# A change to a kernel

A Trainium2 kernel in raw Bass. Each change is traced through the code before it is run; then its result is given, and at the end why.

## The inputs

The reference program's inputs, by name, type and shape:

~~~text
x: float32 [4, 256, 256]
ctx_512: float32 [4, 256, 64]
g_xattn: float32 [1]
g_ffn: float32 [1]
L0_xattn_W_k: float32 [64, 64]
L0_xattn_b_k: float32 [64]
L0_xattn_ln_gamma: float32 [256]
L0_xattn_ln_beta: float32 [256]
L0_ffn_gate_w: float32 [256, 8]
L0_ffn_gate_b: float32 [8]
L0_ffn_w1: float32 [8, 256, 1024]
L0_ffn_b1: float32 [8, 1024]
L0_ffn_w2: float32 [8, 1024, 256]
L0_ffn_b2: float32 [8, 256]
~~~

## The kernel

This version passes the check below. Parts that the changes do not touch are left out, as marked.

~~~python
from contextlib import ExitStack
import concourse.bass as bass
from concourse import mybir
ALU = mybir.AluOpType
ACT = mybir.ActivationFunctionType
F32 = mybir.dt.float32
F16 = mybir.dt.float16
BF16 = mybir.dt.bfloat16
I32 = mybir.dt.int32
U32 = mybir.dt.uint32
P = 128
X_SCALE = 2.0 ** 10
W_SCALE = 2.0 ** 10
H_SCALE = 2.0 ** 6
B2_SCALE = 2.0 ** 6
COMB_SCALE = 2.0 ** 12
LN_EPS = 1e-5
SIM_EPS = 1e-6
def gated_block(nc, x, ctx_kv, g_xattn, g_ffn, w_k, b_k, ln_gamma, ln_beta,
                gate_w, gate_b, w1, b1, w2, b2, out):
    B, S, D = x.shape
    C = ctx_kv.shape[2]
    E, _, F = w1.shape
    N = B * S
    TT = N // P
    HB = S // P
    DC = D // P
    FC = F // P
    KTOP = 2
    JT = N // P
    PAD = 4 * P
    T3 = P // 2
    RW = D + E
    STG = 3
    CH = DC * F
    assert DC * F == FC * D and S == D and HB == 2 and DC == 2 and FC == 8 and E == 8
    xn_rows = nc.dram_tensor("xn_rows", (N + PAD, RW), F32).ap()
    es = ExitStack()
    with es:
        def sb(name, shape, dt):
            return es.enter_context(nc.sbuf_tensor(name, shape, dt))
        def sem(name):
            return es.enter_context(nc.semaphore(name))
        bank = [es.enter_context(nc.psum_tensor(f"bank{i}", [P, 512], F32)) for i in range(8)]
        whi = sb("whi", [P, E, 2, CH], F16)
        wlo = sb("wlo", [P, E, 2, CH], F16)
# ... lines 47 to 77 left out
        ident = sb("ident", [P, P], F32)
        before = sb("before", [P, P], BF16)
# ... lines 80 to 109 left out
        rmask = sb("rmask", [P, TT, KTOP, E], F32)
# ... lines 111 to 132 left out
        xg3 = ctx_sb[:, :, :].rearrange("p a b -> p (a b)")[:, 0:RW]
        wcol = sb("wcol", [P, 3, 2], F32)
        wcol3 = sb("wcol3", [P, 2], F32)
        xhi = [sb("xhi", [P, DC, 2 * P], F16), sim[:, 1, 1, :].bitcast(F16).rearrange("p (c t) -> p c t", c=DC)]
        xlo = [sb("xlo", [P, DC, 2 * P], F16),
               ctx_sb[:, :, :].rearrange("p a b -> p (a b)")[:, RW:RW + D].bitcast(F16).rearrange(
                   "p (c t) -> p c t", c=DC)]
        x3h = neggamma[:, 0:T3].bitcast(F16).rearrange("p (c t) -> p c t", c=DC)
        x3l = neggamma[:, P:P + T3].bitcast(F16).rearrange("p (c t) -> p c t", c=DC)
        x3hi = neggamma[:, 0:P].bitcast(F16).rearrange("p (c t) -> p c t", c=DC)
        x3lo = neggamma[:, P:2 * P].bitcast(F16).rearrange("p (c t) -> p c t", c=DC)
        hact = shared[:, :].rearrange("p (s r t) -> p s r t", s=2, r=2)
        h3act = shared[:, :].rearrange("p (s f t) -> p s f t", s=2, f=FC // 2)
        def halves_of(buf, w):
            flat = buf.bitcast(F16).rearrange("p a b -> p (a b)")
            return flat.rearrange("p (f t) -> p f t", f=FC)
        hhi = [halves_of(buf[:, 0:4, :], 2 * P) for buf in (xn, xs)]
        hlo = [halves_of(buf[:, 4:8, :], 2 * P) for buf in (xn, xs)]
        h3hi = x2T[:, :, :, :].rearrange("p h c t -> p (h c t)").bitcast(F16).rearrange("p (f t) -> p f t", f=FC)
        h3lo = halves_of(kv[:, :, :], P)
        atrow = shared[:, :].bitcast(F16).rearrange("p (t r) -> p t r", t=TT * KTOP)
        atcol = kv[:, :, :].rearrange("p a b -> p (a b)").bitcast(F16).rearrange("p (t c) -> p t c", t=TT * KTOP)
        mean_of = x2T[:, 0, 0, :]
        pT = [xn[:, HB * b:HB * b + HB, :].rearrange("p a b -> p (a b)") for b in range(B)]
        combT = kvT_all[0:3 * E, 0:N // 2].bitcast(F16)
        ysb = [sim[:, 0, :, :]] * (E - 1) + [stage[:, 0, 0:2 * D].rearrange("p (t d) -> p t d", t=2)]
        ysb3 = [sim[:, 1, 0, :], negbeta[:, :]]
        x_in = [sem(f"x_in{b}") for b in range(B)]
        ctx_in = [sem("ctx_in_first"), sem("ctx_in_second")]
        wk_in = sem("wk_in")
        ones_ok = sem("ones_ok")
        small_in = sem("small_in")
        pads_out = sem("pads_out")
        w_in = [[sem(f"w_in{i}_{q}") for q in range(4)] for i in range(STG)]
        b1_in = sem("b1_in")
        consts = sem("consts")
        mean_of_ok = sem("mean_of_ok")
        cneg_ok = sem("cneg_ok")
        ident_ok = sem("ident_ok")
        ones_col = sem("ones_col")
        ebase_ok = sem("ebase_ok")
        wk_t = sem("wk_t")
        wkT_ok = sem("wkT_ok")
        gate_in = sem("gate_in")
        gwb_mm = sem("gwb_mm")
        b1_ok = sem("b1_ok")
# ... lines 179 to 233 left out
        res_out = sem("res_out")
        hi_ok = sem("hi_ok")
        lo_ok = sem("lo_ok")
        tiles_ok = sem("tiles_ok")
        meta_ok = sem("meta_ok")
        xg_in = [sem("xg_in_even"), sem("xg_in_odd")]
        xg_t = sem("xg_t")
        xhi_ok = sem("xhi_ok")
        xlo_ok = sem("xlo_ok")
        gathers_sent = sem("gathers_sent")
        xg3_in = sem("xg3_in")
        xg3_t = sem("xg3_t")
        x3hi_ok = sem("x3hi_ok")
        x3lo_ok = sem("x3lo_ok")
        h_mm = sem("h_mm")
        act_ok = sem("act_ok")
        hhi_ok = sem("hhi_ok")
        hsplit_ok = sem("hsplit_ok")
        y_mm = sem("y_mm")
        y_ok = sem("y_ok")
        added = sem("added")
        h3_mm = sem("h3_mm")
        act3_ok = sem("act3_ok")
        hhi3_ok = sem("hhi3_ok")
        hsplit3_ok = sem("hsplit3_ok")
        y3_mm = sem("y3_mm")
        y3_ok = sem("y3_ok")
        added3 = sem("added3")
        added_last = sem("added_last")
        upper_ok = sem("upper_ok")
        gidx_ok = sem("gidx_ok")
        trial_in = sem("trial_in")
        more_idx = sem("more_idx")
        more_in = sem("more_in")
        more_t = sem("more_t")
        more_xhi = sem("more_xhi")
        more_xlo = sem("more_xlo")
        more_h = sem("more_h")
        more_act = sem("more_act")
        more_hhi = sem("more_hhi")
        more_split = sem("more_split")
        more_y = sem("more_y")
        more_ysb = sem("more_ysb")
        more_added = sem("more_added")
        more_done = sem("more_done")
        NSMALL = 4
        NCONST = 6
        NW = 2 * E
        GROUPS = [range(0, TT // 2), range(TT // 2, TT)]
        EARLY = 3
        PEEL = 2
        BIAS_BANK = [0, 1, 2, 7]
        ORDER = [0] + [n for e in range(1, E) for n in (2 * e, 2 * e - 1)] + [2 * E - 1]
        def w_dram(n):
            e, which = divmod(n, 2)
            src = w2 if which else w1
            return src[e].rearrange("(c p) n -> p c n", p=P)
        def w_stage(i):
            return stage[:, i % STG, :]
        def splits_due(e):
            return [(i, half) for i in range(max(EARLY, 2 * e + 2), min(NW, 2 * e + 4)) for half in range(2)]
        def lows_due(e):
            return [] if e == 0 else splits_due(0) + splits_due(1) if e == 1 else splits_due(e)
        def split_of(n):
            return 2 * ORDER.index(n) + 2
        block = es.enter_context(nc.Block())
        TOP = N // T3 + 2
        def tile_counts(eng):
            return [eng.value_load(packed[0:1, i:i + 1], min_val=0, max_val=sum(TOP << (5 * k) for k in range(E // 2)))
                    for i in range(2)]
        def more_tiles(eng, counts):
            beyond = sum(24 << (5 * i) for i in range(E // 2))
            return eng.snap((counts[0] & beyond) + (counts[1] & beyond), min_val=0, max_val=2 * beyond)
        def units_of(eng, counts, e):
            return eng.snap((counts[e // 4] >> (5 * (e % 4))) & 31, min_val=2, max_val=TOP)
        def has_third(eng, counts, e):
            return units_of(eng, counts, e) > 2 * P // T3 + 2
        def tiles_of(eng, counts, e):
            return eng.snap((units_of(eng, counts, e) + 1) >> 1, min_val=0, max_val=JT + 1)
        @block.sync
        def _(sp):
            sp.dma_start(xs[:, 0:HB, :], x[0].rearrange("(h p) d -> p h d", p=P)).then_inc(x_in[0], 16)
            sp.dma_start(wkT[C:C + 1, :], b_k.unsqueeze(0)).then_inc(wk_in, 16)
            def load_x(b):
                sp.dma_start(xs[:, HB * b:HB * b + HB, :],
                             x[b].rearrange("(h p) d -> p h d", p=P)).then_inc(x_in[b], 16)
# ... lines 320 to 328 left out
            def load_weights(i):
                n = ORDER[i]
                for q in range(4):
                    if i >= STG:
                        sp.wait_ge(hi_ok, 2 * (i - STG) + q // 2 + 1)
                        sp.wait_ge(lo_ok, 2 * (i - STG) + q // 2 + 1)
                    r = slice(q * CH // 4, (q + 1) * CH // 4)
                    if n % 2 == 0:
# ... lines 337 to 350 left out
            def store_rows(b):
                sp.wait_ge(xn2_ok, HB * (b + 1))
                sp.dma_start(xn_rows[b * S:b * S + S, 0:D].rearrange("(h p) d -> p h d", p=P),
                             xn[:, HB * b:HB * b + HB, :]).then_inc(rows_out, 16)
            def store_weights(k):
                t = GROUPS[k]
                sp.wait_ge(comb_ok, k + 1)
                sp.dma_start(xn_rows[t[0] * P:(t[-1] + 1) * P, D:RW].rearrange("(h p) e -> p h e", p=P),
                             comb[:, t[0]:t[-1] + 1, :]).then_inc(comb_out, 16)
# ... lines 360 to 375 left out
            for n in range(STG + 1, NW):
                load_weights(n)
            sp.wait_ge(added, 32 * E)
        @block.scalar
        def _(act):
            def load_ctx(i):
                act.dma_start(ctx_sb[:, 2 * HB * i:2 * HB * (i + 1), 0:C],
                              ctx_kv[2 * i:2 * i + 2].rearrange("b (h p) c -> p (b h) c", p=P)).then_inc(ctx_in[i], 16)
# ... lines 384 to 389 left out
            def wkT_copy():
                act.wait_ge(wk_t, 1)
                nc.scalar.copy(wkT[0:C, :], bank[2][0:C, 0:C]).then_inc(wkT_ok, 1)
            def ctxT_copy(b):
                act.wait_ge(cneg_ok, 1 + b // 2)
                o = b % 2 * S
                nc.scalar.activation(ctxT[:, b * S:b * S + S], bank[6 + b // 2][0:C + 1, o:o + S], ACT.Identity,
                                     bias=cneg[:, b:b + 1], scale=1.0).then_inc(ctxT_ok, 1)
            def keys_copy(b):
                act.wait_ge(kv_mm, b + 1)
                nc.scalar.copy(kv[:, HB * b:HB * b + HB, :].rearrange("p t c -> p (t c)"),
                               bank[2][:, 0:HB * C]).then_inc(kv_ok, 1)
                nc.scalar.copy(kvT[:, b * S:b * S + S], bank[2][0:C, S:2 * S]).then_inc(kvT_ok, 1)
            def pT_copy(b):
                act.wait_ge(p_t, b + 1)
                nc.scalar.copy(pT[b], bank[0][:, :]).then_inc(pT_even, 1)
            def outT_copy(b):
                act.wait_ge(out_mm, b + 1)
                if b >= 2:
                    act.wait_ge(sim_mm, HB * (b - 1))
                nc.scalar.mul(outT[:, b % 2, :], bank[1][0:C, 0:S], float(D) ** -0.5).then_inc(outT_ok, 1)
            def squares(b):
                for h in range(HB):
                    i = HB * b + h
                    act.wait_ge(sim_mm, i + 1)
                    nc.scalar.activation(xn[:, i, :], bank[4 + b % 2 * 2 + h][:, 0:S], ACT.Square,
                                         accum_out=ssq[:, i:i + 1]).then_inc(sq_ok, 1)
            def exponentials(b):
                for h in range(HB):
                    i = HB * b + h
                    act.wait_ge(aff_ok, i + 1)
                    nc.scalar.activation(sim[:, b % 2, h, :], sim[:, b % 2, h, :], ACT.Exp,
                                         bias=negmax[:, i:i + 1], scale=-1.0,
                                         accum_out=esum[:, i:i + 1]).then_inc(exp_ok, 1)
            def squares_of_rows(b):
                act.wait_ge(mneg_ok, 1)
                for i in range(HB * b, HB * b + HB):
                    act.wait_ge(x2_ok, i + 1)
                    nc.scalar.activation(xn[:, i, :], xs[:, i, :], ACT.Square, bias=mneg[:, 2, i:i + 1], scale=1.0,
                                         accum_out=ssq2[:, i:i + 1]).then_inc(sq2_ok, 1)
            def normed(b):
                act.wait_ge(shift_ok, b + 1)
                for i in range(HB * b, HB * b + HB):
                    nc.scalar.activation(xn[:, i, :], xs[:, i, :], ACT.Identity, bias=shift[:, i:i + 1],
                                         scale=rstd[:, 2, i:i + 1]).then_inc(xn2_ok, 1)
            def x2T_copy(b):
                act.wait_ge(x2_t, b + 1)
                if b >= 1:
                    act.wait_ge(lg_mm, b)
                nc.scalar.copy(x2T[:, :, :, :].rearrange("p h c s -> p (h c s)"), bank[0][:, :]).then_inc(x2T_ok, 1)
            def second_exp(k):
                t = slice(GROUPS[k][0], GROUPS[k][-1] + 1)
                act.wait_ge(dif_ok, k + 1)
                nc.scalar.activation(e2[:, t], dif[:, t], ACT.Exp).then_inc(e2_ok, 1)
            def high_part(i, half):
                e, which = divmod(ORDER[i], 2)
                for q in range(2 * half, 2 * half + 2):
                    act.wait_ge(w_in[i % STG][q], 16 * (i // STG + 1))
                r = slice(half * CH // 2, (half + 1) * CH // 2)
                nc.scalar.activation(whi[:, e, which, r], w_stage(i)[:, r], ACT.Copy,
                                     scale=W_SCALE).then_inc(hi_ok, 1)
            wkT_copy()
            ctxT_copy(0)
# ... lines 453 to 490 left out
            for half in range(2):
                act.wait_ge(comb_t, half + 1)
                nc.scalar.copy(combT[:, half * 4 * P:(half + 1) * 4 * P], bank[half][0:3 * E, :]).then_inc(combT_ok, 1)
            nc.scalar.preload_act_table(ACT.Gelu_apprx_tanh)
            for i in range(1, EARLY):
# ... lines 496 to 498 left out
            def token_high(e):
                act.wait_ge(xg_t, e + 1)
                nc.scalar.activation(xhi[e % 2].rearrange("p c t -> p (c t)"), bank[6][:, :], ACT.Copy,
                                     scale=X_SCALE).then_inc(xhi_ok, 1)
            def third_high(e):
                act.wait_ge(xg3_t, e + 1)
                nc.scalar.activation(x3h[:, :, :].rearrange("p c t -> p (c t)"), bank[7][:, 0:DC * T3], ACT.Copy,
                                     scale=X_SCALE).then_inc(x3hi_ok, 1)
            def gelu(e, f, dst, src):
                return nc.scalar.activation(dst, src, ACT.Gelu_apprx_tanh, bias=b1_sb[:, e * FC + f:e * FC + f + 1],
                                            scale=1.0 / (X_SCALE * W_SCALE))
            def gelus(e):
                for q in range(FC // 2):
                    if q == 2 and e + 1 < E:
                        token_high(e + 1)
                    act.wait_ge(h_mm, 4 * e + q + 1)
                    if q >= 2:
                        act.wait_ge(hsplit_ok, 4 * e + q - 1)
                    elif e >= 1:
                        act.wait_ge(hsplit_ok, 4 * e - 1 + q)
                        if e >= 2:
                            act.wait_ge(hsplit3_ok, 2 * (e - 2) + 1 + q)
                    for r in range(2):
                        gelu(e, 2 * q + r, hact[:, q % 2, r, :], bank[q][:, r * 2 * P:(r + 1) * 2 * P]).then_inc(act_ok, 1)
            def rows_back(e):
                for t in range(2):
                    act.wait_ge(y_mm, 2 * e + t + 1)
                    if e == E - 1:
                        act.wait_ge(lo_ok, 2 * NW)
                    elif e >= 1:
                        act.wait_ge(added, 32 * e)
                    nc.scalar.activation(ysb[e][:, t, :], bank[4 + t][:, 0:D], ACT.Copy,
                                         scale=wcol[:, e % 3, t:t + 1]).then_inc(y_ok, 1)
            def third_gelus(e):
                for f in range(FC):
                    if f % 2 == 0:
                        act.wait_ge(h3_mm, 4 * e + f // 2 + 1)
                    if f % 4 == 0:
                        act.wait_ge(hsplit_ok, 4 * min(e + 1, E - 1) + 3 + f // 4)
                    gelu(e, f, h3act[:, f // 4, f % 4, 0:T3],
                         bank[f // 2][:, f % 2 * T3:f % 2 * T3 + T3]).then_inc(act3_ok, 1)
            def third_rows_back(e):
                act.wait_ge(y3_mm, e + 1)
                if e >= 2:
                    act.wait_ge(added3, 16 * (e - 1))
                nc.scalar.activation(ysb3[e % 2][0:T3, :], bank[4][0:T3, 0:D], ACT.Copy,
                                     scale=wcol3[0:T3, e % 2:e % 2 + 1]).then_inc(y3_ok, 1)
            def second_half(e):
                with act.If(has_third(act, counts, e)):
                    third_gelus(e)
                with act.Else():
                    act.sem_inc(act3_ok, FC)
                rows_back(e)
                with act.If(has_third(act, counts, e)):
                    third_rows_back(e)
                with act.Else():
                    act.sem_inc(y3_ok, 1)
            def another_tile(e):
                g = act.snap(tile, min_val=0, max_val=E * JT)
                act.wait_ge(more_t, g + 1)
                nc.scalar.activation(x3hi[:, :, :].rearrange("p c t -> p (c t)"), bank[7][:, 0:D], ACT.Copy,
                                     scale=X_SCALE).then_inc(more_xhi, 1)
                for q in range(FC // 2):
                    act.wait_ge(more_h, g * 4 + q + 1)
                    if q >= 2:
                        act.wait_ge(more_split, g * 4 + q - 1)
                    for r in range(2):
                        gelu(e, 2 * q + r, hact[:, q % 2, r, 0:P], bank[q][:, r * P:r * P + P]).then_inc(more_act, 1)
                act.wait_ge(more_y, g + 1)
                nc.scalar.activation(ysb3[0], bank[4][:, 0:D], ACT.Copy, scale=xg3[:, D + e:D + e + 1]).then_inc(more_ysb, 1)
                act.reg_add(tile, tile, 1)
            token_high(0)
            act.wait_ge(tiles_ok, 1)
            counts = tile_counts(act)
            for e in range(E):
# ... lines 574 to 582 left out
            second_half(E - 1)
            act.wait_ge(hsplit3_ok, 2 * E)
            tile = act.alloc_register("act_tile")
            act.reg_mov(tile, 0)
            with act.If(more_tiles(act, counts) > 0):
                for e in range(E):
                    with act.If(units_of(act, counts, e) > (2 * P + T3) // T3 + 2):
                        tiles_e = tiles_of(act, counts, e)
                        with act.Fori(PEEL + 1, JT + 1) as j:
# ... lines 592 to 594 left out
        def _(pool):
            pg = nc.gpsimd
            steps = [0]
            def link(ins):
                steps[0] += 1
                ins.then_inc(pool_step, 1)
                pool.wait_ge(pool_step, steps[0])
            pg.memset(ones[:, :], 1.0).then_inc(ones_ok, 1)
            link(pg.memset(ident[:, :], 0.0))
            pg.affine_select(out=ident[:, :], in_=ident[:, :], compare_op=ALU.not_equal, fill=1.0, base=0,
                             pattern=[[-1, P]], channel_multiplier=1).then_inc(ident_ok, 1)
            pg.memset(mean_of, 1.0 / D).then_inc(mean_of_ok, 1)
# ... lines 607 to 622 left out
            def scale_b2():
                pool.wait_ge(gate_in, 48)
                pg.tensor_scalar(b2_sb[:, :], b2_sb[:, :], B2_SCALE, 0.0, ALU.mult, ALU.add).then_inc(b2_ok, 1)
                pool.wait_ge(b2_ok, 1)
                pg.tensor_copy(b2_halves[0:E, :], b2_sb[:, :]).then_inc(b2_high_ok, 1)
                pool.wait_ge(b2_high_ok, 1)
                pg.tensor_tensor(b2_low[:, :], b2_sb[:, :], b2_halves[0:E, :], ALU.subtract).then_inc(b2_low_ok, 1)
                pool.wait_ge(ident_ok, 1)
                pg.tensor_copy(identh[:, :], ident[:, :]).then_inc(identh_ok, 1)
            def deviation(k, b):
                t = slice(HB * b, HB * b + HB)
                return pg.tensor_tensor(rstd[:, k, t], veps[:, k, t], halfneg[:, 0:HB], ALU.pow)
            def sim_deviation(b):
                pool.wait_ge(veps2_ok, b + 1)
                deviation(1, b).then_inc(rstd2_ok, 1)
            def row_deviation(b):
                t = slice(HB * b, HB * b + HB)
                pool.wait_ge(sq2_ok, HB * (b + 1))
                pg.tensor_scalar(veps[:, 2, t], ssq2[:, t], 1.0 / D, LN_EPS, ALU.mult, ALU.add).then_inc(veps3_ok, 1)
                pool.wait_ge(veps3_ok, b + 1)
                deviation(2, b).then_inc(rstd3_ok, 1)
                pool.wait_ge(rstd3_ok, b + 1)
                pg.tensor_tensor(shift[:, t], mneg[:, 2, t], rstd[:, 2, t], ALU.mult).then_inc(shift_ok, 1)
# ... lines 646 to 687 left out
            def rows_of(col, n=P):
                return bass.IndirectOffsetOnAxis(ids[0:n, col:col + 1].bitcast(U32), 0)
            def gather_pair(e):
                if e >= 2:
                    pool.wait_ge(xg_t, e - 1)
                    pool.wait_ge(xlo_ok, e - 1)
                for t in range(2):
                    pool.indirect_dma_start(out=xg[e % 2][:, t, :], out_offset=None, in_=xn_rows,
                                            in_offset=rows_of(e * JT + t)).then_inc(xg_in[e % 2], 16)
            def gather_third(e):
                if e >= 1:
                    pool.wait_ge(xg3_t, e)
                    pool.wait_ge(x3lo_ok, e)
                pool.indirect_dma_start(out=xg3[0:T3, :], out_offset=None, in_=xn_rows,
                                        in_offset=rows_of(e * JT + 2, T3)).then_inc(xg3_in, 16)
            def scatter(e):
                if e >= 1:
                    pool.wait_ge(added, 32 * e)
                    pool.wait_ge(added3, 16 * min(e, E - 2))
                for t in range(2):
                    pool.wait_ge(y_ok, 2 * e + t + 1)
                    pool.indirect_dma_start(out=out, out_offset=rows_of(e * JT + t), in_=ysb[e][:, t, :], in_offset=None,
                                            compute_op=ALU.add).then_inc(added, 16)
            def scatter_third(e):
                pool.wait_ge(y3_ok, e + 1)
                pool.indirect_dma_start(out=out, out_offset=rows_of(e * JT + 2, T3), in_=ysb3[e % 2][0:T3, :], in_offset=None,
                                        compute_op=ALU.add).then_inc(added_last if e == E - 1 else added3, 16)
# ... lines 715 to 740 left out
            with pool.If(more_tiles(pool, counts) > 0):
                pool.wait_ge(added, 32 * E)
                pg.iota(ids[0:T3, :].rearrange("p (e j) -> p e j", e=E)[:, :, 2], [[0, E]], base=N,
                        channel_multiplier=1).then_inc(upper_ok, 1)
# ... lines 745 to 766 left out
        def _(dve):
            v = nc.vector
            steps = [0]
            def link(ins):
                steps[0] += 1
                ins.then_inc(dve_step, 1)
                dve.wait_ge(dve_step, steps[0])
            def mark(*instructions):
                for ins in instructions:
                    steps[0] += 1
                    ins.then_inc(dve_step, 1)
                return steps[0]
            def after(count):
                dve.wait_ge(dve_step, count)
# ... lines 781 to 784 left out
            def tiles(b):
                return range(HB * b, HB * b + HB)
            def moments(k, b):
                dve.wait_ge(dve_step, steps[0])
                return mark(*[v.bn_aggr(mv[:, k, i, :], st[:, k, i, :]) for i in tiles(b)])
            def input_stats(b):
                dve.wait_ge(x_in[b], 16)
                for i in tiles(b):
                    mark(v.bn_stats(st[:, 0, i, :], xs[:, i, :]))
                moments(0, b)
            def context_mean(i):
                dve.wait_ge(ctx_t, i + 1)
                link(v.tensor_reduce(cmean[:, 2 * i:2 * i + 2], bank[6 + i][0:C + 1, :].rearrange("p (b s) -> p b s", b=2),
                                     mybir.AxisListType.X, ALU.add))
                v.tensor_scalar(cneg[:, 2 * i:2 * i + 2], cmean[:, 2 * i:2 * i + 2], -1.0 / S, None,
                                ALU.mult).then_inc(cneg_ok, 1)
            def pT_copy(b):
                dve.wait_ge(p_t, b + 1)
                v.tensor_copy(pT[b], bank[0][:, :]).then_inc(pT_odd, 1)
            def sim_variance(b):
                t = slice(HB * b, HB * b + HB)
                dve.wait_ge(sq_ok, HB * (b + 1))
                v.scalar_tensor_tensor(out=veps[:, 1, t], in0=ssq[:, t], scalar=1.0 / S, in1=epsx[:, t],
                                       op0=ALU.mult, op1=ALU.add).then_inc(veps2_ok, 1)
            def affine(b):
                dve.wait_ge(rstd2_ok, b + 1)
                for h in range(HB):
                    i = HB * b + h
                    v.scalar_tensor_tensor(out=sim[:, b % 2, h, :], in0=bank[4 + b % 2 * 2 + h][:, 0:S],
                                           scalar=rstd[:, 1, i:i + 1], in1=neggamma[:, :],
                                           op0=ALU.mult, op1=ALU.mult).then_inc(gam_ok, 1)
                for h in range(HB):
                    i = HB * b + h
                    dve.wait_ge(gam_ok, i + 1)
                    v.tensor_tensor_reduce(sim[:, b % 2, h, :], sim[:, b % 2, h, :], negbeta[:, :], 1.0, 3.0e38,
                                           ALU.add, ALU.min, negmax[:, i:i + 1]).then_inc(aff_ok, 1)
            def add_attended(b):
                t = slice(HB * b, HB * b + HB)
                dve.wait_ge(exp_ok, HB * (b + 1))
                link(v.reciprocal(rsum[:, t], esum[:, t]))
                link(v.tensor_scalar(coef[:, t], rsum[:, t], gates[:, 0:1], None, ALU.mult))
                for h in range(HB):
                    i = HB * b + h
                    v.scalar_tensor_tensor(out=xs[:, i, :], in0=sim[:, b % 2, h, :], scalar=coef[:, i:i + 1],
                                           in1=xs[:, i, :], op0=ALU.mult, op1=ALU.add).then_inc(x2_ok, 1)
            def negative_means():
                link(v.tensor_scalar(gneg[:, :], gates[:, 0:1], -1.0 / S, None, ALU.mult))
                v.tensor_scalar(mneg[:, 2, :], mv[:, 0, :, 0], -1.0, gneg[:, 0:1],
                                ALU.mult, ALU.add).then_inc(mneg_ok, 1)
            def x2T_copy(b):
                dve.wait_ge(x2_t, b + 1)
                dve.wait_ge(lg_mm, b)
                v.tensor_copy(x2T[:, :, :, :].rearrange("p h c s -> p (h c s)"), bank[0][:, :]).then_inc(x2T_second, 1)
# ... lines 838 to 871 left out
            def place_ids(k):
                g = GROUPS[k]
                t = slice(g[0] * KTOP, (g[-1] + 1) * KTOP)
                n = len(g) * KTOP
                v.tensor_tensor(atcol[:, t, :], iota_r[:, 0:E * JT].unsqueeze(1).broadcast_to([P, n, E * JT]),
                                rcf[:, g[0]:g[-1] + 1, :, 1].rearrange("p h c -> p (h c)").unsqueeze(2).broadcast_to(
                                    [P, n, E * JT]), ALU.is_equal).then_inc(atcol_ok, 1)
                for i in g:
                    for c in range(KTOP):
                        v.tensor_scalar(atrow[:, i * KTOP + c, :], iota_r[:, :], rcf[:, i, c, 0:1], idv[:, i:i + 1],
                                        ALU.is_equal, ALU.mult).then_inc(atrow_ok, 1)
            def tile_numbers():
                link(v.tensor_scalar(cntr[:, :], bank[4][0:1, 32:32 + E], float(3 * T3 - 1), None, ALU.add))
                link(v.tensor_scalar(ntile[:, :], cntr[:, :], 6, None, ALU.logical_shift_right))
                link(v.tensor_copy(ntf[:, :], ntile[:, :]))
                link(v.tensor_tensor(npow[:, :], ntf[:, :], powu[:, :], ALU.mult))
                with nc.allow_low_precision(reason="whole numbers below 2 ** 20"):
                    v.tensor_reduce(packed[:, :], npow[:, :].rearrange("p (h e) -> p h e", h=2),
                                    mybir.AxisListType.X, ALU.add).then_inc(tiles_ok, 1)
            def low_part(i, half):
                e, which = divmod(ORDER[i], 2)
                for q in range(2 * half, 2 * half + 2):
                    dve.wait_ge(w_in[i % STG][q], 16 * (i // STG + 1))
                r = slice(half * CH // 2, (half + 1) * CH // 2)
                dve.wait_ge(hi_ok, 2 * i + half + 1)
                v.scalar_tensor_tensor(out=wlo[:, e, which, r], in0=w_stage(i)[:, r], scalar=W_SCALE,
                                       in1=whi[:, e, which, r], op0=ALU.mult,
                                       op1=ALU.subtract).then_inc(lo_ok, 1)
            context_mean(0)
            input_stats(0)
# ... lines 902 to 948 left out
            def token_low(e):
                dve.wait_ge(xg_in[e % 2], 32 * (e // 2 + 1))
                if e >= 3:
                    dve.wait_ge(y_ok, 2 * (e - 2))
                mark(v.tensor_copy(wcol[:, e % 3, :], xg[e % 2][:, :, D + e]))
                dve.wait_ge(xhi_ok, e + 1)
                dve.wait_ge(dve_step, steps[0])
                v.scalar_tensor_tensor(out=xlo[e % 2].rearrange("p c t -> p (c t)"), in0=bank[6][:, :],
                                       scalar=X_SCALE, in1=xhi[e % 2].rearrange("p c t -> p (c t)"),
                                       op0=ALU.mult, op1=ALU.subtract).then_inc(xlo_ok, 1)
            def third_low(e):
                dve.wait_ge(xg3_in, 16 * (e + 1))
                if e >= 2:
                    dve.wait_ge(y3_ok, e - 1)
                mark(v.tensor_copy(wcol3[0:T3, e % 2:e % 2 + 1], xg3[0:T3, D + e:D + e + 1]))
                dve.wait_ge(x3hi_ok, e + 1)
                dve.wait_ge(dve_step, steps[0])
                v.scalar_tensor_tensor(out=x3l[:, :, :].rearrange("p c t -> p (c t)"), in0=bank[7][:, 0:DC * T3],
                                       scalar=X_SCALE, in1=x3h[:, :, :].rearrange("p c t -> p (c t)"),
                                       op0=ALU.mult, op1=ALU.subtract).then_inc(x3lo_ok, 1)
            def high(dst, q, w):
                return v.tensor_scalar(dst[:, 2 * q:2 * q + 2, 0:w], hact[:, q % 2, :, 0:w], H_SCALE, None, ALU.mult)
            def low(dst, hi, q, w):
                return v.scalar_tensor_tensor(out=dst[:, 2 * q:2 * q + 2, 0:w], in0=hact[:, q % 2, :, 0:w],
                                              scalar=H_SCALE, in1=hi[:, 2 * q:2 * q + 2, 0:w], op0=ALU.mult,
                                              op1=ALU.subtract)
            def split_pair(e):
                if e == 1:
                    dve.wait_ge(res_out, 16 * B)
                for q in range(FC // 2):
                    if q == 2 and e + 1 < E:
                        token_low(e + 1)
                    dve.wait_ge(act_ok, FC * e + 2 * q + 2)
                    high(hhi[e % 2], q, 2 * P).then_inc(hhi_ok, 1)
                    dve.wait_ge(hhi_ok, 4 * e + q + 1)
                    low(hlo[e % 2], hhi[e % 2], q, 2 * P).then_inc(hsplit_ok, 1)
            def split_third(e):
                with dve.If(has_third(dve, counts, e)):
                    for k in range(2):
# ... lines 988 to 992 left out
                        v.scalar_tensor_tensor(out=h3lo[:, f, 0:T3], in0=h3act[:, k, :, 0:T3], scalar=H_SCALE,
                                               in1=h3hi[:, f, 0:T3], op0=ALU.mult,
                                               op1=ALU.subtract).then_inc(hsplit3_ok, 1)
                with dve.Else():
                    dve.sem_inc(hhi3_ok, 2)
                    dve.sem_inc(hsplit3_ok, 2)
            def another_tile(e):
                g = dve.snap(tile, min_val=0, max_val=E * JT)
                dve.wait_ge(more_xhi, g + 1)
                v.scalar_tensor_tensor(out=x3lo[:, :, :].rearrange("p c t -> p (c t)"), in0=bank[7][:, 0:D],
                                       scalar=X_SCALE, in1=x3hi[:, :, :].rearrange("p c t -> p (c t)"),
                                       op0=ALU.mult, op1=ALU.subtract).then_inc(more_xlo, 1)
                for q in range(FC // 2):
                    dve.wait_ge(more_act, g * FC + 2 * q + 2)
                    high(h3hi, q, P).then_inc(more_hhi, 1)
                    dve.wait_ge(more_hhi, g * 4 + q + 1)
                    low(h3lo, h3hi, q, P).then_inc(more_split, 1)
                dve.reg_add(tile, tile, 1)
            def add_bias(b):
                dve.wait_ge(bias_mm, b + 1)
                v.scalar_tensor_tensor(out=xs[:, HB * b:HB * b + HB, :].rearrange("p a b -> p (a b)"),
                                       in0=bank[BIAS_BANK[b]][:, :], scalar=1.0 / (B2_SCALE * COMB_SCALE),
                                       in1=xs[:, HB * b:HB * b + HB, :].rearrange("p a b -> p (a b)"),
                                       op0=ALU.mult, op1=ALU.add).then_inc(bias_ok, 1)
# ... lines 1017 to 1050 left out
        def _(pe):
            pe.wait_ge(ident_ok, 1)
            def keep_warm(n):
                for _ in range(n):
                    pe.matmul(bank[3][:, 0:P], ones[:, :], ones[:, :], start=True, stop=True)
            def context(i):
                pe.wait_ge(ctx_in[i], 16)
                for t in range(2 * HB):
                    m = pe.transpose(bank[6 + i][0:C + 1, t * P:t * P + P], ctx_sb[:, 2 * HB * i + t, :], ident[:, :])
                m.then_inc(ctx_t, 1)
            def keys(b):
                pe.wait_ge(ctxT_ok, b + 1)
                if b >= 1:
                    pe.wait_ge(kvT_ok, b)
                for c in range(HB):
                    t = HB * b + c
                    pe.matmul(bank[2][:, c * C:c * C + C], ctxT[:, t * P:t * P + P], wkT[:, :], start=True, stop=True)
                pe.matmul(bank[2][0:C, S:2 * S], wkT[:, :], ctxT[:, b * S:b * S + S],
                          start=True, stop=True).then_inc(kv_mm, 1)
            def transposed(b):
                pe.wait_ge(pT_odd if b % 2 else pT_even, b // 2 + 1)
            def transpose_p(b):
                pe.wait_ge(x_in[b], 16)
                if b >= 1:
                    transposed(b - 1)
                for h in range(HB):
                    for c in range(DC):
                        t = pe.transpose(bank[0][:, c * S + h * P:c * S + h * P + P],
                                         xs[:, HB * b + h, c * P:c * P + P], ident[:, :])
                t.then_inc(p_t, 1)
            def attend(b):
                transposed(b)
                pe.wait_ge(kv_ok, b + 1)
                if b >= 1:
                    pe.wait_ge(outT_ok, b)
                for c in range(DC):
                    m = pe.matmul(bank[1][0:C, 0:S], kv[:, HB * b + c, :], pT[b][:, c * S:c * S + S],
                                  start=(c == 0), stop=(c == DC - 1))
                m.then_inc(out_mm, 1)
            def similarities(b):
                pe.wait_ge(outT_ok, b + 1)
                pe.wait_ge(kvT_ok, b + 1)
                if b == 1:
                    pe.wait_ge(ctxT_ok, B)
                if b >= 2:
                    pe.wait_ge(gam_ok, HB * (b - 1))
                for h in range(HB):
                    pe.matmul(bank[4 + b % 2 * 2 + h][:, 0:S], outT[:, b % 2, h * P:h * P + P],
                              kvT[:, b * S:b * S + S], start=True, stop=True).then_inc(sim_mm, 1)
            def gate_and_bias():
                pe.wait_ge(gate_in, 48)
                pe.wait_ge(b1_in, 16)
                pe.wait_ge(mean_of_ok, 1)
                pe.wait_ge(kvT_ok, B)
                pe.transpose(bank[2][:, 0:E * FC], b1_rows[:, :], ident[0:E * FC, 0:E * FC])
                for c in range(DC):
                    m = pe.matmul(bank[2][:, 128:128 + E], mean_of, gw[:, c, :], start=(c == 0), stop=(c == DC - 1))
                m.then_inc(gwb_mm, 1)
            def rows_transposed(b):
                if b == 1:
                    pe.wait_ge(x2T_second, 1)
                else:
                    pe.wait_ge(x2T_ok, max(b, 1))
# ... lines 1114 to 1164 left out
            def place(k):
                for i in GROUPS[k]:
                    for c in range(KTOP):
                        t = i * KTOP + c
                        pe.wait_ge(atrow_ok, t + 1)
                        pe.wait_ge(atcol_ok, k + 1)
                        if k == 0:
                            keep_warm(4)
                        m = pe.matmul(bank[5][:, 0:E * JT], atrow[:, t, :], atcol[:, t, :],
                                      start=(t == 0), stop=(t == TT * KTOP - 1))
                    m.then_inc(place_mm, 1)
# ... lines 1176 to 1179 left out
            pe.wait_ge(wk_in, 32)
            pe.transpose(bank[2][0:C, 0:C], wk_sb[:, :], ident[0:C, 0:C]).then_inc(wk_t, 1)
            transpose_p(0)
            keep_warm(10)
# ... lines 1184 to 1216 left out
            def weights_transposed(k):
                pe.wait_ge(identh_ok, 1)
                pe.wait_ge(halves_ok, k + 1)
                for i in GROUPS[k]:
                    m = pe.matmul(bank[k][0:3 * E, i % 4 * P:i % 4 * P + P],
                                  comb_halves[:, i, :, :].rearrange("p k e -> p (k e)"), identh[:, :], start=True, stop=True)
                m.then_inc(comb_t, 1)
# ... lines 1224 to 1226 left out
            place(0)
            weights_transposed(1)
            keep_warm(12)
            place(1)
            pe.wait_ge(b2_high_ok, 1)
            pe.wait_ge(b2_copied, 32)
            pe.wait_ge(combT_ok, 2)
            for i in range(TT):
                o = i % HB * D
                m = pe.matmul(bank[BIAS_BANK[i // HB]][:, o:o + D], combT[:, i * P:i * P + P], b2_halves[:, :],
                              start=True, stop=True)
                if i % HB == HB - 1:
                    m.then_inc(bias_mm, 1)
            pe.wait_ge(tiles_ok, 1)
            counts = tile_counts(pe)
            keep_warm(50)
            def transpose_pair(e):
                pe.wait_ge(xg_in[e % 2], 32 * (e // 2 + 1))
                for c in range(DC):
                    for t in range(2):
                        m = pe.transpose(bank[6][:, (2 * c + t) * P:(2 * c + t) * P + P], xg[e % 2][:, t, c * P:c * P + P],
                                         ident[:, :])
                m.then_inc(xg_t, 1)
            def transpose_third(source, n):
                for c in range(DC):
                    m = pe.transpose(bank[7][:, c * n:c * n + n], source[0:n, c * P:c * P + P], ident[0:n, 0:n])
                return m
            def first_product(e, q, w, hi, lo):
                for r in range(2):
                    f = 2 * q + r
                    k = 0
                    for c in range(DC):
                        at = slice(c * F + f * P, c * F + f * P + P)
                        for wt, xt in ((whi, hi), (whi, lo), (wlo, hi)):
                            m = pe.matmul(bank[q][:, r * w:r * w + w], wt[:, e, 0, at], xt[:, c, :],
                                          start=(k == 0), stop=(k == 3 * DC - 1))
                            k += 1
                return m
            def second_product(e, f, o, hi, lo, t, n=P):
                for k, (ht, wt) in enumerate(((hi, whi), (hi, wlo), (lo, whi))):
                    m = pe.matmul(bank[o][0:n, 0:D], ht[:, f, t * P:t * P + n], wt[:, e, 1, f * D:f * D + D],
                                  start=(f == 0 and k == 0), stop=(f == FC - 1 and k == 2))
                return m
            def first_products(e):
                pe.wait_ge(hi_ok, split_of(2 * e))
                pe.wait_ge(lo_ok, split_of(2 * e))
                pe.wait_ge(xlo_ok, e + 1)
                for q in range(FC // 2):
                    if e >= 1:
                        pe.wait_ge(act_ok, FC * (e - 1) + 2 * q + 2)
                    elif q < 3:
                        pe.wait_ge(bias_ok, q + 1)
                    if e >= 2:
                        pe.wait_ge(act3_ok, FC * (e - 2) + 2 * q + 2)
                    first_product(e, q, 2 * P, xhi[e % 2], xlo[e % 2]).then_inc(h_mm, 1)
                    if q == 1 and e + 1 < E:
                        transpose_pair(e + 1)
            def third_first_products(e):
                pe.wait_ge(x3lo_ok, e + 1)
                for q in range(FC // 2):
                    pe.wait_ge(act_ok, FC * min(e + 1, E - 1) + 2 * q + 2)
                    first_product(e, q, T3, x3h, x3l).then_inc(h3_mm, 1)
            def second_products(e):
                pe.wait_ge(hi_ok, split_of(2 * e + 1))
                pe.wait_ge(lo_ok, split_of(2 * e + 1))
                if e >= 1:
                    pe.wait_ge(y_ok, 2 * e)
                    pe.wait_ge(y3_ok, e)
                for t in range(2):
                    for f in range(FC):
                        if t == 0 and f % 2 == 0:
                            pe.wait_ge(hsplit_ok, 4 * e + f // 2 + 1)
                        m = second_product(e, f, 4 + t, hhi[e % 2], hlo[e % 2], t)
                    m.then_inc(y_mm, 1)
            def third_second_products(e):
                pe.wait_ge(y_ok, 2 * e + 1)
                for f in range(FC):
                    if f % 4 == 0:
                        pe.wait_ge(hsplit3_ok, 2 * e + f // 4 + 1)
                    m = second_product(e, f, 4, h3hi, h3lo, 0, T3)
                m.then_inc(y3_mm, 1)
            def second_half(e):
                with pe.If(has_third(pe, counts, e)):
                    third_first_products(e)
                with pe.Else():
                    pe.sem_inc(h3_mm, 4)
                second_products(e)
                with pe.If(has_third(pe, counts, e)):
                    third_second_products(e)
                with pe.Else():
                    pe.sem_inc(y3_mm, 1)
            def gathered_third(e):
                pe.wait_ge(xg3_in, 16 * (e + 1))
                if e >= 1:
                    pe.wait_ge(x3lo_ok, e)
                else:
                    pe.wait_ge(bias_ok, B)
                transpose_third(xg3, T3).then_inc(xg3_t, 1)
            def another_tile(e):
                g = pe.snap(tile, min_val=0, max_val=E * JT)
                pe.wait_ge(more_in, g * 16 + 16)
                transpose_third(xg3, P).then_inc(more_t, 1)
                pe.wait_ge(more_xlo, g + 1)
                for q in range(FC // 2):
                    first_product(e, q, P, x3hi, x3lo).then_inc(more_h, 1)
                for f in range(FC):
                    if f % 2 == 0:
                        pe.wait_ge(more_split, g * 4 + f // 2 + 1)
                    m = second_product(e, f, 4, h3hi, h3lo, 0)
                m.then_inc(more_y, 1)
                pe.reg_add(tile, tile, 1)
# ... lines 1338 to 1345 left out
            pe.wait_ge(act3_ok, FC * E)
            pe.wait_ge(y3_ok, E)
            tile = pe.alloc_register("pe_tile")
            pe.reg_mov(tile, 0)
            with pe.If(more_tiles(pe, counts) > 0):
                for e in range(E):
                    with pe.If(units_of(pe, counts, e) > (2 * P + T3) // T3 + 2):
                        tiles_e = tiles_of(pe, counts, e)
                        with pe.Fori(PEEL + 1, JT + 1) as j:
                            with pe.If(tiles_e > j):
                                another_tile(e)
_INS = ['x', 'ctx_512', 'g_xattn', 'g_ffn', 'L0_xattn_W_k', 'L0_xattn_b_k', 'L0_xattn_ln_gamma', 'L0_xattn_ln_beta',
        'L0_ffn_gate_w', 'L0_ffn_gate_b', 'L0_ffn_w1', 'L0_ffn_b1', 'L0_ffn_w2', 'L0_ffn_b2']
def kernel(**inputs):
# ... lines 1360 to 1365 left out
    for name in _INS:
        a = _np.ascontiguousarray(inputs[name])
        arrays[f"in_{name}"] = a
        args.append(nc.dram_tensor(f"in_{name}", a.shape, _mybir.dt.from_np(a.dtype), kind="ExternalInput").ap())
    B, S, D = inputs['x'].shape
    out = nc.dram_tensor("out_rows", (B * S + 512, D), _mybir.dt.float32, kind="ExternalOutput").ap()
# ... lines 1372 to 1375 left out
~~~

## The check

Each version is built for the chip and then run in the instruction-level simulator with its race detector on. The run must end, and the outputs must be finite and agree with the reference within bounds. A version can fail by a data race, a semaphore race, a deadlock, NaN or inf, wrong values, a read of memory that it has not written, or a refusal by the build. The simulator fills memory that was never written with NaN and refuses most reads of bytes that still belong to an earlier tile.

## Change 1, to the kernel above

~~~diff
--- before.py
+++ after.py
@@ -157,6 +157,7 @@
         combT = kvT_all[0:3 * E, 0:N // 2].bitcast(F16)
         ysb = [sim[:, 0, :, :]] * (E - 1) + [stage[:, 0, 0:2 * D].rearrange("p (t d) -> p t d", t=2)]
         ysb3 = [sim[:, 1, 0, :], negbeta[:, :]]
+        y3T = rmask[:, :, :, :].rearrange("p a b c -> p (a b c)").rearrange("p (c t) -> p c t", c=DC)
         x_in = [sem(f"x_in{b}") for b in range(B)]
         ctx_in = [sem("ctx_in_first"), sem("ctx_in_second")]
         wk_in = sem("wk_in")
@@ -256,6 +257,8 @@
         act3_ok = sem("act3_ok")
         hhi3_ok = sem("hhi3_ok")
         hsplit3_ok = sem("hsplit3_ok")
+        y3T_mm = sem("y3T_mm")
+        y3T_ok = sem("y3T_ok")
         y3_mm = sem("y3_mm")
         y3_ok = sem("y3_ok")
         added3 = sem("added3")
@@ -520,15 +523,17 @@
                             act.wait_ge(hsplit3_ok, 2 * (e - 2) + 1 + q)
                     for r in range(2):
                         gelu(e, 2 * q + r, hact[:, q % 2, r, :], bank[q][:, r * 2 * P:(r + 1) * 2 * P]).then_inc(act_ok, 1)
-            def rows_back(e):
-                for t in range(2):
-                    act.wait_ge(y_mm, 2 * e + t + 1)
-                    if e == E - 1:
-                        act.wait_ge(lo_ok, 2 * NW)
-                    elif e >= 1:
-                        act.wait_ge(added, 32 * e)
-                    nc.scalar.activation(ysb[e][:, t, :], bank[4 + t][:, 0:D], ACT.Copy,
-                                         scale=wcol[:, e % 3, t:t + 1]).then_inc(y_ok, 1)
+            def rows_back(e, t):
+                act.wait_ge(y_mm, 2 * e + t + 1)
+                if e == E - 1:
+                    act.wait_ge(lo_ok, 2 * NW)
+                elif e >= 1:
+                    act.wait_ge(added, 32 * e)
+                nc.scalar.activation(ysb[e][:, t, :], bank[4 + t][:, 0:D], ACT.Copy,
+                                     scale=wcol[:, e % 3, t:t + 1]).then_inc(y_ok, 1)
+            def third_columns(e):
+                act.wait_ge(y3T_mm, e + 1)
+                nc.scalar.copy(y3T[:, :, :].rearrange("p c t -> p (c t)"), bank[6][:, 0:DC * T3]).then_inc(y3T_ok, 1)
             def third_gelus(e):
                 for f in range(FC):
                     if f % 2 == 0:
@@ -541,17 +546,21 @@
                 act.wait_ge(y3_mm, e + 1)
                 if e >= 2:
                     act.wait_ge(added3, 16 * (e - 1))
-                nc.scalar.activation(ysb3[e % 2][0:T3, :], bank[4][0:T3, 0:D], ACT.Copy,
+                nc.scalar.activation(ysb3[e % 2][0:T3, :], bank[6][0:T3, D:2 * D], ACT.Copy,
                                      scale=wcol3[0:T3, e % 2:e % 2 + 1]).then_inc(y3_ok, 1)
             def second_half(e):
                 with act.If(has_third(act, counts, e)):
                     third_gelus(e)
                 with act.Else():
                     act.sem_inc(act3_ok, FC)
-                rows_back(e)
+                rows_back(e, 0)
                 with act.If(has_third(act, counts, e)):
+                    third_columns(e)
+                    rows_back(e, 1)
                     third_rows_back(e)
                 with act.Else():
+                    act.sem_inc(y3T_ok, 1)
+                    rows_back(e, 1)
                     act.sem_inc(y3_ok, 1)
             def another_tile(e):
                 g = act.snap(tile, min_val=0, max_val=E * JT)
@@ -1242,6 +1251,8 @@
             keep_warm(50)
             def transpose_pair(e):
                 pe.wait_ge(xg_in[e % 2], 32 * (e // 2 + 1))
+                if e >= 3:
+                    pe.wait_ge(y3_ok, e - 2)
                 for c in range(DC):
                     for t in range(2):
                         m = pe.transpose(bank[6][:, (2 * c + t) * P:(2 * c + t) * P + P], xg[e % 2][:, t, c * P:c * P + P],
@@ -1286,34 +1297,47 @@
                 for q in range(FC // 2):
                     pe.wait_ge(act_ok, FC * min(e + 1, E - 1) + 2 * q + 2)
                     first_product(e, q, T3, x3h, x3l).then_inc(h3_mm, 1)
-            def second_products(e):
-                pe.wait_ge(hi_ok, split_of(2 * e + 1))
-                pe.wait_ge(lo_ok, split_of(2 * e + 1))
-                if e >= 1:
-                    pe.wait_ge(y_ok, 2 * e)
-                    pe.wait_ge(y3_ok, e)
-                for t in range(2):
-                    for f in range(FC):
-                        if t == 0 and f % 2 == 0:
-                            pe.wait_ge(hsplit_ok, 4 * e + f // 2 + 1)
-                        m = second_product(e, f, 4 + t, hhi[e % 2], hlo[e % 2], t)
+            def second_products(e, t, chunks):
+                for f in chunks:
+                    if t == 0 and f % 2 == 0:
+                        pe.wait_ge(hsplit_ok, 4 * e + f // 2 + 1)
+                    m = second_product(e, f, 4 + t, hhi[e % 2], hlo[e % 2], t)
+                if f == FC - 1:
                     m.then_inc(y_mm, 1)
             def third_second_products(e):
-                pe.wait_ge(y_ok, 2 * e + 1)
-                for f in range(FC):
-                    if f % 4 == 0:
-                        pe.wait_ge(hsplit3_ok, 2 * e + f // 4 + 1)
-                    m = second_product(e, f, 4, h3hi, h3lo, 0, T3)
+                pe.wait_ge(xlo_ok, min(e + 3, E))
+                for c in range(DC):
+                    for f in range(FC):
+                        if c == 0 and f % 4 == 0:
+                            pe.wait_ge(hsplit3_ok, 2 * e + f // 4 + 1)
+                        at = slice(f * D + c * P, f * D + c * P + P)
+                        for k, (ht, wt) in enumerate(((h3hi, whi), (h3lo, whi), (h3hi, wlo))):
+                            m = pe.matmul(bank[6][:, c * T3:c * T3 + T3], wt[:, e, 1, at], ht[:, f, 0:T3],
+                                          start=(f == 0 and k == 0), stop=(f == FC - 1 and k == 2))
+                m.then_inc(y3T_mm, 1)
+            def third_transposed_back(e):
+                pe.wait_ge(y3T_ok, e + 1)
+                for c in range(DC):
+                    m = pe.transpose(bank[6][0:T3, D + c * P:D + c * P + P], y3T[:, c, :], ident[:, :])
                 m.then_inc(y3_mm, 1)
             def second_half(e):
                 with pe.If(has_third(pe, counts, e)):
                     third_first_products(e)
                 with pe.Else():
                     pe.sem_inc(h3_mm, 4)
-                second_products(e)
+                pe.wait_ge(hi_ok, split_of(2 * e + 1))
+                pe.wait_ge(lo_ok, split_of(2 * e + 1))
+                if e >= 1:
+                    pe.wait_ge(y_ok, 2 * e)
+                second_products(e, 0, range(FC))
+                second_products(e, 1, range(FC - 2))
                 with pe.If(has_third(pe, counts, e)):
                     third_second_products(e)
+                    second_products(e, 1, range(FC - 2, FC))
+                    third_transposed_back(e)
                 with pe.Else():
+                    pe.sem_inc(y3T_mm, 1)
+                    second_products(e, 1, range(FC - 2, FC))
                     pe.sem_inc(y3_mm, 1)
             def gathered_third(e):
                 pe.wait_ge(xg3_in, 16 * (e + 1))
~~~

### Trace

1. The hunks, in diff order.
 - `y3T` is a view of `rmask`: 8·2·8 = 128 fp32 per partition, seen as [128, 2, 64].
 - New semaphores: `y3T_mm`, `y3T_ok`.
 - ACT: `rows_back(e, t)` handles one t. `third_columns` copies bank 6 columns 0:128 into `y3T`.
 - ACT: `third_rows_back` now reads bank 6 [0:64, 256:512] in place of bank 4.
 - ACT: `second_half` is reordered, and its else arm adds `sem_inc(y3T_ok, 1)`.
 - PE: `transpose_pair` gains `y3_ok >= e - 2` for e >= 3.
 - PE: `second_products` is split by t and chunk, and its `y3_ok >= e` wait goes.
 - PE: `third_second_products` writes bank 6 columns 0:128. `third_transposed_back` writes bank 6 [0:64, 256:512].
 - PE: `second_half` takes over the weight and `y_ok` waits.

2. Shapes. `wt[:, e, 1, at]` is [128, 128] with `at = f*D + c*P`, the same layout as the old `f * D:f * D + D`. The moving operand `h3hi[:, f, 0:64]` is fp16. The output is [128, 64] in bank 6 at `c*64`. The three terms (high·high, low·high, high·low) are the old ones. The transpose takes [128, 64] fp32 with `ident` [128, 128] and gives [64, 128] at 256 + 128c, ending at column 512, inside one bank. ACT reads PSUM, writes SBUF and reads back [64, 256]. These are legal, and the value is the same sum scaled by the same `wcol3`.

3. Accumulation bits. Does the c = 1 start in bank 6 damage c = 0? The Trainium skill's PSUM page says the first matmul clears bits of the bank, not data. The c = 0 group has already ended at f = 7, k = 2, so its sums stay. The transposes also come after it. The t = 1 group in bank 5 stays open from f = 5 to f = 6 while PE works in bank 6; another bank's bits are untouched. `m.then_inc(y_mm, 1)` fires only for `f == FC - 1`: t = 0 once, t = 1 once after f = 7, so `y_mm` reaches 2e + 2.

4. Bank 6 against token pairs. The PE main loop is left out. `third_first_products` waits for `act_ok` of e + 1, so `first_products(e+1)` precedes `second_half(e)`. That call transposes pair e + 2.
 - e = 0: `xlo_ok >= 3` means `token_low(2)` has read bank 6; it waited for `xhi_ok`, so ACT has read it too.
 - e = 4: 7, pair 6.
 - e = 6: min(9, 8) = 8, the last pair.
 In the other direction, pair 3 is issued in `first_products(2)` after `second_half(0)`. It waits for `y3_ok >= 1`, which is `third_rows_back(0)`. Pair 7 waits for 5, `third_rows_back(4)`, the last one before it. Pairs 1 and 2 precede any third product.

5. Bank 6 between consecutive thirds. May `third_second_products(e+1)` write bank 6 while `third_rows_back(e)` is reading it? For e + 1 <= 5, pair e + 3 carries the wait. For e + 1 = 6 and 7, `xlo_ok >= 8` is already met. At 7 the first product still waits for `hsplit3_ok >= 15`. That comes from the DVE after `act3_ok` of `third_gelus(7)`, which ACT issues after `third_rows_back(6)`. ScalarE is a strict FIFO per the Trainium skill's TensorE page. The same chain holds for 6, so bank 6 is free given ACT's in-order execution.

6. Within one third: ACT `third_columns` waits for `y3T_mm >= e + 1`, and PE meanwhile writes bank 5. The transposes wait for `y3T_ok >= e + 1`, so ACT has left bank 6. `third_rows_back` waits for `y3_mm >= e + 1`. The next `y3T` write follows that wait on ACT, so PE's read has ended.

7. Bank 4 and bank 5. `second_products(e, 0)` waits for `y_ok >= 2e`, covering both `rows_back(e-1)` reads. The third no longer uses bank 4, so the removed `y3_ok` wait had one data purpose, now void. `hhi[e % 2]` is rewritten by `split_pair(e+2)`, which needs `act_ok` of `gelus(e+2)`. ACT issues those after `rows_back(e, 1)` waited for `y_mm >= 2e + 2`.

8. What else did the removed wait order? Take expert 6 with a third and expert 7 without. PE's transposes raise `y3_mm` from 6 to 7 on completion; the else arm of 7 later runs `pe.sem_inc(y3_mm, 1)`. Formerly `y3_ok >= 7` stood between. Now PE waits in `second_half(7)` only for `hi_ok`, `lo_ok` 32, `y_ok >= 14` and `hsplit_ok`, none of which follows the transposes. ACT's wait `y3_mm >= 7` might then be met by the sequencer's increment, which the PSUM page says waits for dispatch only. ACT's `y3_ok` has the same shape. For earlier experts the wait in `transpose_pair` restores the order.

9. How strong is that? It needs counts with a third at 6 and none at 7 (or 5 and 6, where `hi_ok >= 30` may order it, on left-out lines). Also 48 matmuls lie between the transposes and the `sem_inc`. The DVE may carry the same pattern already: `hsplit3_ok` is raised by instructions in `split_third(6)`, then by `dve.sem_inc(hsplit3_ok, 2)` in 7, with no wait between in what is printed of `split_third`, though the DVE loop and part of `split_third` are left out. The possibility stays open but is conditional on data and on the detector's view of `sem_inc`.

10. The other semaphores. `y3T_mm` by matmul at e and by `sem_inc` at e + 1 is separated by PE's wait on `y3T_ok`. `y3T_ok` is separated by ACT's wait on `y3_mm`. Each arm adds one.

11. Deadlock? ACT: `rows_back(e,0)`, columns, `rows_back(e,1)`, third rows. PE: t = 0, six chunks of t = 1, third, two chunks, transposes. Each wait names something earlier in the other's order. Pair 3's `y3_ok >= 1` needs PE `second_half(0)`, already issued. `third_rows_back(e)` needs `added3` of e − 2; the pool loop is left out, but scatters that far back do not need the new pair.

12. `y3T` against `rmask`: its readers are on left-out lines. The first `y3T` write needs third products, which need gathered rows, `ids`, `place` and `rcf`; if `rmask` only feeds those ranks, its reads come earlier.

13. Forecast: a pass is likelier. The riskiest new access is the third product in bank 6, closed by `pe.wait_ge(xlo_ok, min(e + 3, E))` one way and `pe.wait_ge(y3_ok, e - 2)` the other. The main residual risk is the semaphore race of step 8 at the last experts, then an unseen `rmask` reader.

Verdict before the run: it passes the check (chance of passing: 69 in 100).

### Result

The version failed with a semaphore race.

~~~text
SemaphoreRace: PE (I-5780) increments semaphore 217:y3_mm from 6 to 7 and is not ordered after Activation (I-885)'s wait for it >= 6, which can be met by PE (I-5525) (incremented it to 6) and also by this update: on hardware the wait may pass after either.
~~~

## Trying a fix

Steps 8 and 9 found it, naming experts 5 and 6. PE's 6 to 7 is expert 6's else arm, `pe.sem_inc(y3_mm, 1)`; ACT's `>= 6` belongs to `third_rows_back(5)`. The repair needs `y3_ok >= e` before the last `y_mm`, which also orders ACT's own `sem_inc(y3_ok, 1)`.

~~~diff
--- before.py
+++ after.py
@@ -1332,4 +1332,6 @@
                 second_products(e, 0, range(FC))
                 second_products(e, 1, range(FC - 2))
+                if e >= 1:
+                    pe.wait_ge(y3_ok, e)
                 with pe.If(has_third(pe, counts, e)):
                     third_second_products(e)
~~~

At expert 6 PE now waits for `y3_ok >= 6`, which ACT raises after its `y3_mm >= 6` wait, so both arms order the next increment. The last `y_mm` also follows, so `y3_ok` is ordered on ACT. The wait is later than the removed one and needs only expert e - 1, so a deadlock is unlikely. An unseen `rmask` reader, or another race that this one hid, remains the main risk. Chance of passing: 80 in 100.

The patched version passed the check.

The pass confirms that the wait closes the order; it was not run on a chip. The patch cures the fault, for ACT's `y3_ok` increment too. At experts 6 and 7, in the arm without a third, it gives up the overlap of `third_rows_back(e - 1)` with the last two t = 1 chunks; t = 0 and six chunks keep theirs. In the arm with a third the transposes already had an order through `y3T_ok`. The expert and arm rest partly on the left-out PE loop.

## Why change 1 failed

An increment that a wait for at least a count did not count is safe when ordered after the wait, or after the increments that it counted. The removed `pe.wait_ge(y3_ok, e)` gave that order in both arms.

The Trainium skill's PSUM page says that a sequencer increment waits for dispatch only. Yet 96 matmuls lie between expert 5's transposes and the increment if the left-out PE loop runs `first_products(7)` between them, as step 4 reads it. That is more than TensorE's queue of 64, which makes an early increment improbable.

The trace in hindsight. Steps 8 and 9 came to the place but kept it only as a residual risk. Step 8 worked through experts 6 and 7 and asked whether the increment could overtake the transposes. It did not ask the same of e = 6 against ACT's wait of e = 5. Its last sentence, that for earlier experts the wait in `transpose_pair` restores the order, is false for that pair: the last such wait is for `y3_ok >= 5`, in the transposes of pair 7, so it orders expert 5's increment but not expert 6's.

Step 9 set 5 and 6 aside because "`hi_ok >= 30` may order it", and leaned on 48 matmuls and on the DVE having "the same pattern already". The matmul count and the DVE pattern are not waits. The placement of the splits is not printed, so `hi_ok >= 30` was left unchecked, and the message shows that it does not give the order. `hsplit_ok` up to 28 follows `gelus(6)`, `act3_ok` up to 48 follows `third_gelus(5)`, and `y_ok >= 12` follows `rows_back(5, 1)`; all three come before that wait on ACT.

Listing the largest `y3_ok` value PE has waited for at each increment would have shown it: 5 before the increment to 6, still 5 before the increment to 7. Step 7's "one data purpose, now void" was true of data, but the wait also ordered the semaphore. The condition on data was no ground to discount the risk, since `second_half` has both arms for every expert and the input's counts choose between them.

To carry over. When a consumer-to-producer wait is removed because its buffer has moved, check for each increment of the counting semaphore, in the else arm too, that it is still ordered after the consumer's previous wait or after the increments which that wait counted. Check the last trips, where a replacement wait with a lag such as `e - 2` stops.
